# Order of the Vector engine's work within a step of the pipelined non-local attention kernel: residual addition against the low-part evacuation of the transposed probabilities

A Trainium2 kernel in raw Bass, reviewed for correctness before it was run.

## The reference

~~~python
import numpy as np
import jax
import jax.numpy as jnp
def _softmax(x, axis=-1):
    return jax.nn.softmax(x, axis=axis)
def _gelu(x):
    return jax.nn.gelu(x, approximate=True)
def _silu(x):
    return jax.nn.silu(x)
def _sigmoid(x):
    return jax.nn.sigmoid(x)
def _layernorm(x, axis=-1, eps=1e-05):
    m = jnp.mean(x, axis=axis, keepdims=True)
    v = jnp.var(x, axis=axis, keepdims=True)
    return (x - m) / jnp.sqrt(v + eps)
def _scatter_add(tgt, idx, src, axis=0):
    return tgt.at[idx].add(src)
def _segment_sum(src, seg, n):
    return jax.ops.segment_sum(src, seg, n)
kernel_name = 'mk_conv_seq_d1_conv_nchw256_r2_31b3e3'
def setup_inputs(seed: int=0):
    np.random.seed(seed)
    _w = jnp.asarray
    def _rec_inputs():
        import jax
        import jax.numpy as jnp
        _gk = jax.random.key(seed)
        x = 7.22e-05 + 1 * jax.random.normal(jax.random.fold_in(_gk, 1), (8, 128, 32, 32), jnp.float32)
        return x
    x = _rec_inputs()
    def _L0_conv_setup():
        import jax, jax.numpy as jnp
        import numpy as np
        BN_EPS = 1e-05
        key = jax.random.key(seed)
        ks = jax.random.split(key, 8)
        B, C, H, W = (8, 128, 32, 32)
        Ci = 64
        s_in = 1.0 / np.sqrt(C)
        s_int = 1.0 / np.sqrt(Ci)
        return {'x': jax.random.normal(ks[0], (B, C, H, W), jnp.float32), 'w_g': jax.random.normal(ks[1], (Ci, C), jnp.float32) * s_in, 'b_g': jnp.zeros((Ci,), jnp.float32), 'w_theta': jax.random.normal(ks[2], (Ci, C), jnp.float32) * s_in, 'b_theta': jnp.zeros((Ci,), jnp.float32), 'w_phi': jax.random.normal(ks[3], (Ci, C), jnp.float32) * s_in, 'b_phi': jnp.zeros((Ci,), jnp.float32), 'w_out': jax.random.normal(ks[4], (C, Ci), jnp.float32) * s_int, 'b_out': jnp.zeros((C,), jnp.float32), 'bn_gamma': jnp.ones((C,), jnp.float32), 'bn_beta': jnp.zeros((C,), jnp.float32), 'bn_mean': jnp.zeros((C,), jnp.float32), 'bn_var': jnp.ones((C,), jnp.float32)}
    _L0_conv_all = _L0_conv_setup()
    _L0_conv_in = {k: v for k, v in _L0_conv_all.items() if k in ('w_g', 'b_g', 'w_theta', 'b_theta', 'w_phi', 'b_phi', 'w_out', 'b_out', 'bn_gamma', 'bn_beta', 'bn_mean', 'bn_var')}
    del _L0_conv_all
    return {'x': x, 'L0_conv_w_g': _L0_conv_in['w_g'], 'L0_conv_b_g': _L0_conv_in['b_g'], 'L0_conv_w_theta': _L0_conv_in['w_theta'], 'L0_conv_b_theta': _L0_conv_in['b_theta'], 'L0_conv_w_phi': _L0_conv_in['w_phi'], 'L0_conv_b_phi': _L0_conv_in['b_phi'], 'L0_conv_w_out': _L0_conv_in['w_out'], 'L0_conv_b_out': _L0_conv_in['b_out'], 'L0_conv_bn_gamma': _L0_conv_in['bn_gamma'], 'L0_conv_bn_beta': _L0_conv_in['bn_beta'], 'L0_conv_bn_mean': _L0_conv_in['bn_mean'], 'L0_conv_bn_var': _L0_conv_in['bn_var']}
def reference(x, L0_conv_w_g, L0_conv_b_g, L0_conv_w_theta, L0_conv_b_theta, L0_conv_w_phi, L0_conv_b_phi, L0_conv_w_out, L0_conv_b_out, L0_conv_bn_gamma, L0_conv_bn_beta, L0_conv_bn_mean, L0_conv_bn_var):
    import jax
    import jax.numpy as jnp
    def _L0_conv_ref(x, w_g, b_g, w_theta, b_theta, w_phi, b_phi, w_out, b_out, bn_gamma, bn_beta, bn_mean, bn_var):
        import jax, jax.numpy as jnp
        import numpy as np
        BN_EPS = 1e-05
        B, C, H, W = x.shape
        Ci = w_g.shape[0]
        N = H * W
        g = (jnp.einsum('bchw,oc->bhwo', x, w_g) + b_g).reshape(B, N, Ci)
        theta = (jnp.einsum('bchw,oc->bhwo', x, w_theta) + b_theta).reshape(B, N, Ci)
        phi = (jnp.einsum('bchw,oc->bohw', x, w_phi) + b_phi[:, None, None]).reshape(B, Ci, N)
        att = jax.nn.softmax(jnp.einsum('bnc,bcm->bnm', theta, phi), axis=-1)
        y = jnp.einsum('bnm,bmc->bnc', att, g).reshape(B, H, W, Ci)
        out = jnp.einsum('bhwc,oc->bohw', y, w_out) + b_out[:, None, None]
        inv = bn_gamma / jnp.sqrt(bn_var + BN_EPS)
        out = out * inv[:, None, None] + (bn_beta - bn_mean * inv)[:, None, None]
        return x + out
    def _gn(v, G=32, eps=1e-05):
        B_, C_, H_, W_ = v.shape
        g = v.reshape(B_, G, C_ // G, H_, W_)
        m = jnp.mean(g, axis=(2, 3, 4), keepdims=True)
        s = jnp.var(g, axis=(2, 3, 4), keepdims=True)
        return ((g - m) / jnp.sqrt(s + eps)).reshape(v.shape)
    def _ln_c(v, eps=1e-06):
        m = jnp.mean(v, axis=1, keepdims=True)
        s = jnp.var(v, axis=1, keepdims=True)
        return (v - m) / jnp.sqrt(s + eps)
    def _ln_t(v, eps=1e-05):
        m = jnp.mean(v, axis=-1, keepdims=True)
        s = jnp.var(v, axis=-1, keepdims=True)
        return (v - m) / jnp.sqrt(s + eps)
    def _to_tokens(v):
        B_, C_, H_, W_ = v.shape
        return v.reshape(B_, C_, H_ * W_).transpose(0, 2, 1)
    def _from_tokens(t, like):
        B_, C_, H_, W_ = like.shape
        return t.transpose(0, 2, 1).reshape(B_, C_, H_, W_)
    x = _L0_conv_ref(x, L0_conv_w_g, L0_conv_b_g, L0_conv_w_theta, L0_conv_b_theta, L0_conv_w_phi, L0_conv_b_phi, L0_conv_w_out, L0_conv_b_out, L0_conv_bn_gamma, L0_conv_bn_beta, L0_conv_bn_mean, L0_conv_bn_var)
    return x
_drawn_inputs = setup_inputs
def setup_inputs(seed=0):
    import zlib
    import numpy as np
    out = dict(_drawn_inputs(seed))
    spreads = {'L0_conv_b_g': (0.0, 0.1),
     'L0_conv_b_theta': (0.0, 0.1),
     'L0_conv_b_phi': (0.0, 0.1),
     'L0_conv_b_out': (0.0, 0.1),
     'L0_conv_bn_gamma': (1.0, 0.2),
     'L0_conv_bn_beta': (0.0, 0.1),
     'L0_conv_bn_mean': (0.0, 0.1),
     'L0_conv_bn_var': (1.0, 0.2)}
    factors = {}
    for name, (base, spread) in spreads.items():
        noise = np.random.default_rng([zlib.crc32(name.encode()), seed]).standard_normal(out[name].shape)
        drawn = base * np.exp(spread * noise) if base else spread * noise
        out[name] = jnp.asarray(drawn.astype(out[name].dtype))
    for name, factor in factors.items():
        out[name] = (out[name] * factor).astype(out[name].dtype)
    return out
~~~

## The kernel before

This version passed the check below.

~~~python
def build_nonlocal_attention(nc, x, w_tp_t, w_g_t, w_out_t, channel_vectors, out):
    from contextlib import ExitStack
    import concourse.bass as bass
    from concourse import mybir
    F32 = mybir.dt.float32
    F32R = mybir.dt.float32r
    F16 = mybir.dt.float16
    ALU = mybir.AluOpType
    ACT = mybir.ActivationFunctionType
    AX = mybir.AxisListType
    B, C, H, W = x.shape
    N = H * W
    CI = w_g_t.shape[1]
    P = 128
    BANK = 512
    EPS = 1e-5
    PROB_SCALE = 2.0 ** 15
    G_TOP = 2.0 ** 14
    G_LEAST = 1e-30
    MT = N // P
    TILES = B * MT
    HALF_TILES = BANK // P
    HALVES = TILES // HALF_TILES
    PER_IMAGE = N // BANK
    STEPS = 2 * MT
    LAG = 4
    FIRST_G_LATER = 3
    STACKS = 6
    PROB_RING = 4
    WARM_UP = 10
    LAST_PIECES = (slice(0, BANK - P), slice(BANK - P, BANK))
    FIRST_ORDER = ((0, 0), (1, 0), (1, 1), (0, 1))
    assert (C, CI, MT, PER_IMAGE, HALF_TILES) == (P, P // 2, 8, 2, 4) and B % 2 == 0
    x_v = x.rearrange("b c h w -> c b (h w)")
    out_v = out.rearrange("b c h w -> c b (h w)")
    with ExitStack() as ctx:
        def sbuf(name, shape, dt):
            return ctx.enter_context(nc.sbuf_tensor(name, shape, dt))
        def psum(name, shape, dt=F32):
            return ctx.enter_context(nc.psum_tensor(name, shape, dt))
        def sem(name):
            return ctx.enter_context(nc.semaphore(name))
        w_tp = sbuf("w_tp", [P, 4 * CI], F32)
        wg = sbuf("wg", [P, CI], F32)
        w_tp_hi = sbuf("w_tp_hi", [P, P], F32R)
        w_tp_lo = sbuf("w_tp_lo", [P, P], F32R)
        wout = sbuf("wout", [P, C + 1], F32)
        vec = sbuf("vec", [P, 8], F32)
        ident = sbuf("ident", [P, P], F32)
        warm = sbuf("warm", [P, P], F32)
        table_probe = sbuf("table_probe", [P, 1], F32)
        bn = sbuf("bn", [P, 8], F32)
        BIAS_TP, BIAS_TT, BIAS_PP, B_OUT, GAMMA, BETA, MEAN, VAR = (vec[:, i:i + 1] for i in range(8))
        VAR_EPS, STD, RSTD, INV, MEAN_INV, BETA_SHIFT, BIAS_SUM, SHIFT = (bn[:, i:i + 1] for i in range(8))
        x_in = [sbuf(f"x_in{i}", [P, N], F32) for i in range(2)]
        x_hi = sbuf("x_hi", [P, N], F32R)
        x_lo = sbuf("x_lo", [P, N], F32R)
        qk = sbuf("qk", [P, N], F32)
        hi = sbuf("hi", [P, N], F32R)
        lo = sbuf("lo", [P, N], F32R)
        theta_hl = [sbuf(f"theta_hl{i}", [P, N], F32R) for i in range(2)]
        phi_hh = [sbuf(f"phi_hh{i}", [P, N], F32R) for i in range(2)]
        phi_ll = [sbuf(f"phi_ll{i}", [P, N], F32R) for i in range(2)]
        g_channels = sbuf("g_channels", [P, BANK], F32)
        g_raw = sbuf("g_raw", [P, MT, CI], F32)
        g_scaled = sbuf("g_scaled", [P, MT, CI], F32)
        g_parts = [sbuf(f"g_parts{i}", [P, MT, 2 * CI], F16) for i in range(2)]
        g_peak = sbuf("g_peak", [P, 2], F32)
        g_peak_all = sbuf("g_peak_all", [P, 2], F32)
        g_unit = sbuf("g_unit", [P, 2], F32)
        g_factor = sbuf("g_factor", [P, 2], F32)
        y_unit = sbuf("y_unit", [P, 2], F32)
        resid = [sbuf(f"resid{i}", [P, N], F32) for i in range(2)]
        probs = [sbuf(f"probs{i}", [P, N], F32) for i in range(PROB_RING)]
        neg_max = sbuf("neg_max", [P, STEPS], F32)
        row_sum = sbuf("row_sum", [P, STEPS], F32)
        inv_sum = sbuf("inv_sum", [P, STEPS], F32)
        pt_hi = [sbuf(f"pt_hi{i}", [P, MT, BANK], F16) for i in range(2)]
        pt_lo = [sbuf(f"pt_lo{i}", [P, MT, BANK], F16) for i in range(2)]
        y_norm = sbuf("y_norm", [P, BANK], F32)
        ps_scores = [psum(f"ps_scores{i}", [P, N]) for i in range(2)]
        ps_flip = [psum(f"ps_flip{i}", [P, BANK]) for i in range(2)]
        ps_y = psum("ps_y", [P, BANK])
        ps_misc = psum("ps_misc", [P, BANK])
        w_tp_in = sem("w_tp_in")
        w_g_in = sem("w_g_in")
        w_out_in = sem("w_out_in")
        vectors_in = sem("vectors_in")
        x_arrived = [[sem(f"x_arrived{i}{c}") for c in range(PER_IMAGE)] for i in range(2)]
        stacked = [sem(f"stacked{i}") for i in range(2)]
        stored = [sem(f"stored{i}") for i in range(2)]
        ident_zero = sem("ident_zero")
        ident_ready = sem("ident_ready")
        warm_ready = sem("warm_ready")
        bn_step = sem("bn_step")
        bn_std = sem("bn_std")
        g_bias_ready = sem("g_bias_ready")
        shift_ready = sem("shift_ready")
        first_proj = sem("first_proj")
        first_hi = sem("first_hi")
        first_lo = sem("first_lo")
        w_hi_ready = sem("w_hi_ready")
        w_lo_ready = sem("w_lo_ready")
        x_hi_ready = sem("x_hi_ready")
        x_lo_ready = sem("x_lo_ready")
        proj_ready = sem("proj_ready")
        proj_out = sem("proj_out")
        hi_ready = sem("hi_ready")
        lo_ready = sem("lo_ready")
        g_ready = sem("g_ready")
        g_channels_out = sem("g_channels_out")
        g_flipped = sem("g_flipped")
        g_out = sem("g_out")
        g_peak_ready = sem("g_peak_ready")
        g_peak_everywhere = sem("g_peak_everywhere")
        g_unit_ready = sem("g_unit_ready")
        g_factor_ready = sem("g_factor_ready")
        g_hi_ready = sem("g_hi_ready")
        g_scaled_ready = sem("g_scaled_ready")
        g_split = sem("g_split")
        resid_ready = sem("resid_ready")
        scores_ready = sem("scores_ready")
        max_ready = sem("max_ready")
        probs_ready = sem("probs_ready")
        flipped = sem("flipped")
        pt_hi_ready = sem("pt_hi_ready")
        pt_lo_ready = sem("pt_lo_ready")
        y_ready = sem("y_ready")
        inv_sum_ready = sem("inv_sum_ready")
        probs_scaled = sem("probs_scaled")
        y_unit_ready = sem("y_unit_ready")
        y_scaled = sem("y_scaled")
        conv_ready = sem("conv_ready")
        result_ready = sem("result_ready")
        block = ctx.enter_context(nc.Block())
        def tile_at(it, k):
            return it * STEPS + k
        def half_at(it, k):
            return it * (STEPS // HALF_TILES) + k // HALF_TILES
        def image_at(it, k):
            return it * (STEPS // MT) + k // MT
        def exists(index, count):
            return not isinstance(index, int) or 0 <= index < count
        def wait(eng, semaphore, value):
            if not isinstance(value, int) or value > 0:
                eng.wait_ge(semaphore, value)
        def tile_is(it, k, t):
            return isinstance(it, int) and tile_at(it, k) == t
        def is_first(image):
            return isinstance(image, int) and image == 0
        def g_step(image, j):
            return j + FIRST_G_LATER if is_first(image) else j
        def run_steps(eng, step, head=MT):
            turns = (TILES - head - MT) // STEPS
            for k in range(head):
                step(0, k)
            with eng.Fori(0, turns) as it:
                for k in range(head, head + STEPS):
                    step(it, k)
            for k in range(head, TILES - turns * STEPS + LAG):
                step(turns, k)
        @block.sync
        def _(sp):
            def load_x(b, r):
                for c in range(PER_IMAGE):
                    cols = slice(c * BANK, (c + 1) * BANK)
                    src = x_v[:, b, cols] if isinstance(b, int) else x_v[:, bass.ds(b, 1), cols]
                    sp.dma_start(x_in[r][:, cols], src).then_inc(x_arrived[r][c], 16)
            load_x(0, 0)
            sp.dma_start(wg[:, :], w_g_t).then_inc(w_g_in, 16)
            sp.dma_start(wout[0:CI, :], w_out_t).then_inc(w_out_in, 16)
            sp.dma_start(wout[CI:P, :], w_out_t).then_inc(w_out_in, 16)
            load_x(1, 1)
            def store(it, k):
                h = half_at(it, k)
                if not exists(h, HALVES):
                    return
                part = (k // HALF_TILES) % PER_IMAGE
                ring = (k // MT) % 2
                sp.wait_ge(result_ready, h + 1)
                cols = slice(part * BANK, (part + 1) * BANK)
                dst = out_v[:, image_at(it, k), cols] if isinstance(h, int) else \
                    out_v[:, bass.ds(image_at(it, k), 1), cols]
                sp.dma_start(dst, resid[ring][:, cols]).then_inc(stored[ring], 16)
            def restack(target, to, source, start, r):
                sp.dma_start(target[to:to + CI, :].bitcast(F32),
                             source[start:start + CI, :].bitcast(F32)).then_inc(stacked[r], 16)
            def image(it, k):
                b, r = image_at(it, k), (k // MT) % 2
                store(it, k - 2 * MT + HALF_TILES)
                if exists(b + 2, B):
                    sp.wait_ge(g_ready, b + 1)
                    sp.wait_ge(resid_ready, b + 1)
                    load_x(b + 2, r)
                if exists(b + 1, B):
                    sp.wait_ge(hi_ready, b + 1)
                    restack(theta_hl[1 - r], 0, hi, 0, 1 - r)
                    restack(phi_hh[1 - r], 0, hi, CI, 1 - r)
                    restack(phi_hh[1 - r], CI, hi, CI, 1 - r)
                store(it, k - MT)
                if exists(b + 1, B):
                    sp.wait_ge(lo_ready, 2 * b + 2)
                    restack(theta_hl[1 - r], CI, lo, 0, 1 - r)
                    restack(phi_ll[1 - r], 0, lo, CI, 1 - r)
                    restack(phi_ll[1 - r], CI, lo, CI, 1 - r)
            image(0, 0)
            image(0, MT)
            with sp.Fori(1, B // 2 - 1) as it:
                image(it, 0)
                image(it, MT)
            image(B // 2 - 1, 0)
            image(B // 2 - 1, MT)
            store(B // 2, -2 * MT + HALF_TILES)
            store(B // 2, -MT)
            for n, piece in enumerate(LAST_PIECES):
                sp.wait_ge(result_ready, HALVES + n)
                cols = slice(N - BANK + piece.start, N - BANK + piece.stop)
                sp.dma_start(out_v[:, B - 1, cols], resid[1][:, cols]).then_inc(stored[1], 16)
            sp.wait_ge(stored[0], 16 * HALVES // 2)
            sp.wait_ge(stored[1], 16 * (HALVES // 2 + 1))
        @block.gpsimd
        def _(pool):
            nc.gpsimd.memset(ident[:, :], 0.0).then_inc(ident_zero, 1)
            pool.wait_ge(ident_zero, 1)
            nc.gpsimd.affine_select(out=ident[:, :], in_=ident[:, :], compare_op=ALU.not_equal, fill=1.0,
                                    base=0, pattern=[[-1, P]], channel_multiplier=1).then_inc(ident_ready, 1)
            level = pool.alloc_register("level")
            def hold(semaphore, value):
                if not isinstance(value, int):
                    pool.reg_mov(level, value)
                    pool.wait_ge(ident_ready, 1)
                    pool.wait_ge(semaphore, level)
                elif value > 0:
                    pool.wait_ge(semaphore, value)
            def step(it, k):
                b, j, r = image_at(it, k), k % MT, k // MT % 2
                t = tile_at(it, k - 1)
                if exists(t, TILES):
                    p = probs[(k - 1) % PROB_RING]
                    at = (k - 1) % STEPS
                    hold(inv_sum_ready, t + 1)
                    nc.gpsimd.tensor_scalar(out=p[:, :], in0=p[:, :], scalar1=inv_sum[:, at:at + 1],
                                            scalar2=1.0, op0=ALU.mult, op1=ALU.mult).then_inc(probs_scaled, 1)
                if tile_is(it, k, 1):
                    spread_peak(0, 0)
                if j == g_step(b, 0) and exists(b, B):
                    hold(g_factor_ready, b + 1)
                    nc.gpsimd.tensor_scalar(out=g_parts[r][:, :, 0:CI], in0=g_raw[:, :, :],
                                            scalar1=g_factor[:, r:r + 1], scalar2=1.0,
                                            op0=ALU.mult, op1=ALU.mult).then_inc(g_hi_ready, 1)
                    nc.gpsimd.tensor_scalar(out=g_scaled[:, :, :], in0=g_raw[:, :, :],
                                            scalar1=g_factor[:, r:r + 1], scalar2=1.0,
                                            op0=ALU.mult, op1=ALU.mult).then_inc(g_scaled_ready, 1)
                if j == g_step(b, 1) and exists(b, B):
                    hold(g_hi_ready, b + 1)
                    hold(g_scaled_ready, b + 1)
                    nc.gpsimd.tensor_tensor(g_parts[r][:, :, CI:2 * CI], g_scaled[:, :, :],
                                            g_parts[r][:, :, 0:CI], ALU.subtract).then_inc(g_split, 1)
                if j == 2 and exists(b + 1, B):
                    hold(proj_out, 2 * b + 2)
                    if exists(b - 1, B) or not isinstance(b, int):
                        hold(stacked[r], it * 16 * STACKS + 16 * STACKS * ((k // MT + 1) // 2))
                    nc.gpsimd.tensor_scalar(out=hi[:, :], in0=qk[:, :], scalar1=1.0, scalar2=0.0,
                                            op0=ALU.mult, op1=ALU.add).then_inc(hi_ready, 1)
                if j in (3, 4) and exists(b + 1, B):
                    cols = slice((j - 3) * BANK, (j - 2) * BANK)
                    hold(hi_ready, b + 1)
                    nc.gpsimd.tensor_tensor(lo[:, cols], qk[:, cols], hi[:, cols].bitcast(F32),
                                            ALU.subtract).then_inc(lo_ready, 1)
                if j == 5 and exists(b + 2, B):
                    hold(g_ready, b + 2)
                    split_x(it * 16 + 16 * (k // STEPS + 2), r, 0)
                if j in (6, 7) and exists(b + 2, B):
                    split_x(b + 2, r, j - 5)
                if j == 1 and exists(b, B):
                    hold(shift_ready, 1)
                    for c in range(PER_IMAGE):
                        hold(x_arrived[r][c], it * 16 + 16 * (k // STEPS + 1))
                    hold(stored[r], it * 16 * PER_IMAGE + 16 * PER_IMAGE * (k // STEPS))
                    nc.gpsimd.tensor_scalar(out=resid[r][:, :], in0=x_in[r][:, :], scalar1=SHIFT, scalar2=1.0,
                                            op0=ALU.add, op1=ALU.mult).then_inc(resid_ready, 1)
                if j == 7 and exists(b + 1, B):
                    spread_peak(b + 1, 1 - r)
            def split_x(count, r, part):
                if part == 0:
                    for c in range(PER_IMAGE):
                        hold(x_arrived[r][c], count)
                    nc.gpsimd.tensor_scalar(out=x_hi[:, :], in0=x_in[r][:, :], scalar1=1.0, scalar2=0.0,
                                            op0=ALU.mult, op1=ALU.add).then_inc(x_hi_ready, 1)
                else:
                    cols = slice((part - 1) * BANK, part * BANK)
                    hold(x_hi_ready, count)
                    nc.gpsimd.tensor_tensor(x_lo[:, cols], x_in[r][:, cols], x_hi[:, cols].bitcast(F32),
                                            ALU.subtract).then_inc(x_lo_ready, 1)
            def spread_peak(b, r):
                hold(g_peak_ready, b + 1)
                nc.gpsimd.partition_all_reduce(g_peak_all[:, r:r + 1], g_peak[:, r:r + 1], P,
                                               bass.bass_isa.ReduceOp.max).then_inc(g_peak_everywhere, 1)
            theta_phi = w_tp[:, CI:3 * CI]
            pool.wait_ge(w_tp_in, 16)
            nc.gpsimd.tensor_scalar(out=w_tp_hi[:, :], in0=theta_phi, scalar1=1.0, scalar2=0.0,
                                    op0=ALU.mult, op1=ALU.add).then_inc(w_hi_ready, 1)
            pool.wait_ge(w_hi_ready, 1)
            nc.gpsimd.tensor_tensor(w_tp_lo[:, :], theta_phi, w_tp_hi[:, :].bitcast(F32),
                                    ALU.subtract).then_inc(w_lo_ready, 1)
            split_x(16, 1, 0)
            split_x(1, 1, 1)
            split_x(1, 1, 2)
            run_steps(pool, step, head=STEPS)
        @block.scalar
        def _(act):
            def evacuate_g(b, source, target):
                wait(act, g_split, b)
                nc.scalar.activation(target, source, ACT.Copy).then_inc(g_out, 1)
            def scale_y(h, r, source, cols):
                act.wait_ge(y_ready, h + 1)
                nc.scalar.activation(y_norm[:, cols], source, ACT.Copy,
                                     scale=y_unit[:, r:r + 1]).then_inc(y_scaled, 1)
            act.dma_start(w_tp[:, :], w_tp_t).then_inc(w_tp_in, 16)
            act.dma_start(vec[:, :], channel_vectors).then_inc(vectors_in, 16)
            act.wait_ge(bn_step, 1)
            nc.scalar.activation(STD, VAR_EPS, ACT.Sqrt).then_inc(bn_std, 1)
            act.wait_ge(bn_std, 1)
            nc.scalar.activation(table_probe[:, :], STD, ACT.Exp)
            for n, (is_phi, c) in enumerate(FIRST_ORDER):
                cols = slice(c * BANK, (c + 1) * BANK)
                target, bias = ((theta_hl[0], BIAS_TT), (phi_hh[0], BIAS_PP))[is_phi]
                act.wait_ge(first_proj, n + 1)
                nc.scalar.activation(target[:, cols], ps_scores[1 - is_phi][:, cols], ACT.Identity,
                                     bias=bias).then_inc(first_hi, 1)
            act.wait_ge(g_ready, 1)
            evacuate_g(0, ps_flip[0][:, :], g_raw[:, :, :].rearrange("p t c -> p (t c)"))
            def step(it, k):
                image, j = image_at(it, k), k % MT
                if j in (1, 2) and exists(image + 1, B):
                    c = j - 1
                    act.wait_ge(proj_ready, 2 * image + c + 1)
                    wait(act, lo_ready, 2 * image)
                    nc.scalar.activation(qk[:, c * BANK:(c + 1) * BANK], ps_misc[:, :], ACT.Identity,
                                         bias=BIAS_TP).then_inc(proj_out, 1)
                h = half_at(it, k - 10)
                if j % HALF_TILES == 2 and exists(h, HALVES - 2):
                    act.wait_ge(y_unit_ready, image_at(it, k - 10) + 1)
                    scale_y(h, (k - 10) // MT % 2, ps_y[:, :], slice(0, BANK))
                if tile_is(it, k, TILES + 1):
                    scale_y(HALVES - 2, 1, ps_y[:, :], slice(0, BANK))
                if j == 4 and exists(image + 1, B):
                    act.wait_ge(g_ready, image + 2)
                    nc.scalar.activation(g_channels[:, :], ps_misc[:, :], ACT.Copy).then_inc(g_channels_out, 1)
                if j == 5 and exists(image + 1, B):
                    act.wait_ge(g_flipped, image + 1)
                    evacuate_g(image + 1, ps_misc[:, :].rearrange("p (a c i) -> p a c i", c=PER_IMAGE, i=CI),
                               g_raw[:, :, :].rearrange("p (c a) i -> p a c i", c=PER_IMAGE))
                t = tile_at(it, k - 2)
                if exists(t, TILES):
                    slot, ring = (k - 2) % HALF_TILES, (k - 2) // HALF_TILES % 2
                    if slot == 0:
                        wait(act, y_ready, half_at(it, k - 2) - 1)
                    for c in range(2):
                        act.wait_ge(flipped, 2 * t + c + 1)
                        nc.scalar.activation(
                            pt_hi[ring][:, c * HALF_TILES:(c + 1) * HALF_TILES, slot * P:(slot + 1) * P],
                            ps_flip[c][:, :].rearrange("p (a n) -> p a n", n=P),
                            ACT.Copy, scale=PROB_SCALE).then_inc(pt_hi_ready, 1)
                t = tile_at(it, k)
                if exists(t, TILES):
                    act.wait_ge(max_ready, t + 1)
                    wait(act, flipped, 2 * (t - PROB_RING) + 2)
                    nc.scalar.activation(probs[k % PROB_RING][:, :], ps_scores[k % 2][:, :], ACT.Exp,
                                         bias=neg_max[:, k % STEPS:k % STEPS + 1],
                                         accum_out=row_sum[:, k % STEPS:k % STEPS + 1]).then_inc(probs_ready, 1)
            run_steps(act, step)
            act.wait_ge(conv_ready, HALVES - 1)
            scale_y(HALVES - 1, 1, ps_y[:, LAST_PIECES[0]], LAST_PIECES[0])
            scale_y(HALVES, 1, ps_scores[0][:, 0:P], LAST_PIECES[1])
        @block.vector
        def _(dve):
            nc.vector.memset(warm[:, :], 0.0).then_inc(warm_ready, 1)
            dve.wait_ge(vectors_in, 16)
            nc.vector.tensor_scalar(out=VAR_EPS, in0=VAR, scalar1=EPS, scalar2=None,
                                    op0=ALU.add).then_inc(bn_step, 1)
            dve.wait_ge(bn_std, 1)
            nc.vector.reciprocal(RSTD, STD).then_inc(bn_step, 1)
            dve.wait_ge(bn_step, 2)
            nc.vector.tensor_tensor(INV, GAMMA, RSTD, ALU.mult).then_inc(bn_step, 1)
            dve.wait_ge(bn_step, 3)
            nc.vector.tensor_tensor(MEAN_INV, MEAN, INV, ALU.mult).then_inc(bn_step, 1)
            dve.wait_ge(bn_step, 4)
            nc.vector.tensor_tensor(BETA_SHIFT, BETA, MEAN_INV, ALU.subtract).then_inc(bn_step, 1)
            for n, (is_phi, c) in enumerate(FIRST_ORDER):
                cols = slice(c * BANK, (c + 1) * BANK)
                high, target, bias, rows = ((theta_hl[0], theta_hl[0], BIAS_TT, slice(CI, P)),
                                            (phi_hh[0], phi_ll[0], BIAS_PP, slice(0, P)))[is_phi]
                dve.wait_ge(first_hi, n + 1)
                nc.vector.scalar_tensor_tensor(out=target[rows, cols], in0=ps_scores[1 - is_phi][rows, cols],
                                               scalar=bias[rows, :], in1=high[rows, cols].bitcast(F32),
                                               op0=ALU.add, op1=ALU.subtract).then_inc(first_lo, 1)
            def peak_of_g(b, r):
                dve.wait_ge(g_out, b + 1)
                wait(dve, g_peak_everywhere, b - 1)
                nc.vector.tensor_reduce(out=g_peak[:, r:r + 1], in_=g_raw[:, :, :], op=ALU.max, axis=AX.XY,
                                        apply_absolute_value=True).then_inc(g_peak_ready, 1)
            def row_maximum(t, k):
                dve.wait_ge(scores_ready, t + 1)
                nc.vector.tensor_reduce(out=neg_max[:, k % STEPS:k % STEPS + 1], in_=ps_scores[k % 2][:, :],
                                        op=ALU.max, axis=AX.X, negate=True).then_inc(max_ready, 1)
            def add_residual(h, target, source):
                dve.wait_ge(conv_ready, h + 1)
                nc.vector.scalar_tensor_tensor(out=target, in0=source, scalar=INV, in1=target,
                                               op0=ALU.mult, op1=ALU.add).then_inc(result_ready, 1)
            row_maximum(0, 0)
            dve.wait_ge(g_bias_ready, 1)
            nc.vector.tensor_tensor(BIAS_SUM, ps_flip[1][:, 0:1], B_OUT, ALU.add).then_inc(bn_step, 1)
            dve.wait_ge(bn_step, 6)
            nc.vector.scalar_tensor_tensor(out=SHIFT, in0=BIAS_SUM, scalar=INV, in1=BETA_SHIFT,
                                           op0=ALU.mult, op1=ALU.add).then_inc(shift_ready, 1)
            def step(it, k):
                image, j = image_at(it, k), k % MT
                t = tile_at(it, k - 1)
                if exists(t, TILES):
                    at = (k - 1) % STEPS
                    dve.wait_ge(probs_ready, t + 1)
                    nc.vector.reciprocal(inv_sum[:, at:at + 1], row_sum[:, at:at + 1]).then_inc(inv_sum_ready, 1)
                h = half_at(it, k - 11)
                if j % HALF_TILES == 3 and exists(h, HALVES - 2):
                    ring, part = (k - 11) // MT % 2, (k - 11) // HALF_TILES % PER_IMAGE
                    dve.wait_ge(resid_ready, image_at(it, k - 11) + 1)
                    add_residual(h, resid[ring][:, part * BANK:(part + 1) * BANK], ps_misc[:, :])
                if tile_is(it, k, 1):
                    peak_of_g(0, 0)
                if j == 6 and exists(image + 1, B):
                    peak_of_g(image + 1, (k // MT + 1) % 2)
                if j == (2 if is_first(image) else 0) and exists(image, B):
                    r = k // MT % 2
                    dve.wait_ge(g_peak_everywhere, image + 1)
                    nc.vector.tensor_scalar(out=g_unit[:, r:r + 1], in0=g_peak_all[:, r:r + 1],
                                            scalar1=G_LEAST, scalar2=1.0 / G_TOP,
                                            op0=ALU.max, op1=ALU.mult).then_inc(g_unit_ready, 1)
                    dve.wait_ge(g_unit_ready, image + 1)
                    nc.vector.reciprocal(g_factor[:, r:r + 1], g_unit[:, r:r + 1]).then_inc(g_factor_ready, 1)
                    nc.vector.tensor_scalar(out=y_unit[:, r:r + 1], in0=g_unit[:, r:r + 1],
                                            scalar1=1.0 / PROB_SCALE, scalar2=None,
                                            op0=ALU.mult).then_inc(y_unit_ready, 1)
                t = tile_at(it, k - 2)
                if exists(t, TILES):
                    slot, ring = (k - 2) % HALF_TILES, (k - 2) // HALF_TILES % 2
                    for c in range(2):
                        where = (slice(None), slice(c * HALF_TILES, (c + 1) * HALF_TILES),
                                 slice(slot * P, (slot + 1) * P))
                        dve.wait_ge(pt_hi_ready, 2 * t + c + 1)
                        nc.vector.scalar_tensor_tensor(
                            out=pt_lo[ring][where], in0=ps_flip[c][:, :].rearrange("p (a n) -> p a n", n=P),
                            scalar=PROB_SCALE, in1=pt_hi[ring][where],
                            op0=ALU.mult, op1=ALU.subtract).then_inc(pt_lo_ready, 1)
                t = tile_at(it, k + 1)
                if exists(t, TILES):
                    row_maximum(t, k + 1)
            run_steps(dve, step)
            dve.wait_ge(resid_ready, B)
            add_residual(HALVES - 2, resid[1][:, 0:BANK], ps_misc[:, :])
            add_residual(HALVES - 1, resid[1][:, BANK:N - P], ps_scores[1][:, 0:BANK - P])
            add_residual(HALVES, resid[1][:, N - P:N], ps_scores[0][:, BANK:BANK + P])
        @block.tensor
        def _(pe):
            def project(weights, c, r, arrived, target, done):
                pe.wait_ge(x_arrived[r][c], arrived)
                nc.tensor.matmul(target, weights, x_in[r][:, c * BANK:(c + 1) * BANK],
                                 start=True, stop=True).then_inc(done, 1)
            def first_g(tiles):
                for m in tiles:
                    last = nc.tensor.matmul(ps_flip[0][:, m * CI:(m + 1) * CI], x_in[0][:, m * P:(m + 1) * P],
                                            wg[:, :], start=True, stop=True)
                return last
            def scores(t, it, k):
                r, cols = k // MT % 2, slice(k % MT * P, (k % MT + 1) * P)
                if k % MT == 0 and not (isinstance(t, int) and t == 0):
                    pe.wait_ge(stacked[r], it * 16 * STACKS + 16 * STACKS * ((k // MT + 1) // 2))
                if isinstance(t, int) and t < 2:
                    pe.wait_ge(first_lo, (len(FIRST_ORDER) - 1, len(FIRST_ORDER))[t])
                wait(pe, probs_ready, t - 1)
                for n, phi in enumerate((phi_hh[r], phi_ll[r])):
                    for c in range(PER_IMAGE):
                        cc = slice(c * BANK, (c + 1) * BANK)
                        last = nc.tensor.matmul(ps_scores[k % 2][:, cc], theta_hl[r][:, cols], phi[:, cc],
                                                start=(n == 0), stop=(n == 1))
                last.then_inc(scores_ready, 1)
            def weighted_sum(quarters, ring, r, target, to, cols):
                g = g_parts[r]
                for quarter in quarters:
                    for m in (2 * quarter, 2 * quarter + 1):
                        nc.tensor.matmul(target[:, to], g[:, m, :], pt_hi[ring][:, m, cols],
                                         start=(m == 0), stop=False, skip_group_check=True)
                    for side in range(2):
                        m = 2 * quarter + side
                        last = nc.tensor.matmul(target[side * CI:(side + 1) * CI, to], g[:, m, 0:CI],
                                                pt_lo[ring][:, m, cols], start=False, stop=(m >= MT - 2),
                                                skip_group_check=True)
                if quarters[-1] == HALF_TILES - 1:
                    last.then_inc(y_ready, 1)
            def convolve(h, target, cols):
                pe.wait_ge(y_scaled, h + 1)
                nc.tensor.matmul(target, wout[:, 0:C], y_norm[:, cols],
                                 start=True, stop=True).then_inc(conv_ready, 1)
            pe.wait_ge(warm_ready, 1)
            for _ in range(WARM_UP):
                nc.tensor.matmul(ps_y[:, 0:P], warm[:, :], warm[:, :], start=True, stop=True)
            pe.wait_ge(w_tp_in, 16)
            for is_phi, c in FIRST_ORDER:
                project(w_tp[:, 2 * CI * is_phi:2 * CI * (is_phi + 1)], c, 0, 16,
                        ps_scores[1 - is_phi][:, c * BANK:(c + 1) * BANK], first_proj)
            pe.wait_ge(w_g_in, 16)
            first_g(range(MT // 2))
            scores(0, 0, 0)
            first_g(range(MT // 2, MT)).then_inc(g_ready, 1)
            pe.wait_ge(w_out_in, 32)
            nc.tensor.matmul(ps_flip[1][:, 0:1], wout[0:CI, 0:C], wout[0:CI, C:C + 1],
                             start=True, stop=True).then_inc(g_bias_ready, 1)
            pe.wait_ge(ident_ready, 1)
            def step(it, k):
                image, j = image_at(it, k), k % MT
                t = tile_at(it, k - 2)
                if exists(t, TILES):
                    pe.wait_ge(probs_scaled, t + 1)
                    for c in range(2):
                        if isinstance(t, int) and t == 0:
                            pe.wait_ge(*((g_out, 1), (shift_ready, 1))[c])
                        wait(pe, pt_lo_ready, 2 * t + c - 1)
                        for a in range(HALF_TILES):
                            m = c * HALF_TILES + a
                            last = nc.tensor.transpose(ps_flip[c][:, a * P:(a + 1) * P],
                                                       probs[(k - 2) % PROB_RING][:, m * P:(m + 1) * P],
                                                       ident[:, :])
                        last.then_inc(flipped, 1)
                t = tile_at(it, k + 1)
                if exists(t, TILES):
                    scores(t, it, k + 1)
                image, j = image_at(it, k), k % MT
                more = exists(image + 1, B)
                if j in (0, 1) and more:
                    if j == 0:
                        if isinstance(image, int) and image == 0:
                            pe.wait_ge(w_lo_ready, 1)
                        pe.wait_ge(x_lo_ready, 2 * image + 2)
                    else:
                        pe.wait_ge(proj_out, 2 * image + 1)
                    cols = slice(j * BANK, (j + 1) * BANK)
                    for n, (w, xs) in enumerate(((w_tp_hi, x_hi), (w_tp_lo, x_hi), (w_tp_hi, x_lo))):
                        last = nc.tensor.matmul(ps_misc[:, :], w[:, :], xs[:, cols],
                                                start=(n == 0), stop=(n == 2))
                    last.then_inc(proj_ready, 1)
                h = half_at(it, k - 10)
                if j % HALF_TILES == 2 and exists(h, HALVES - 2):
                    if more:
                        pe.wait_ge(*((proj_out, 2 * image + 2) if j == 2 else (g_out, image + 2)))
                    else:
                        wait(pe, result_ready, h)
                    convolve(h, ps_misc[:, :], slice(0, BANK))
                if j == 3 and more:
                    wait(pe, proj_out, 2 * image + 2)
                    wait(pe, result_ready, 2 * image - 1)
                    for c in range(PER_IMAGE):
                        last = nc.tensor.matmul(ps_misc[c * CI:(c + 1) * CI, :], wg[:, :],
                                                x_in[(k // MT + 1) % 2][:, c * BANK:(c + 1) * BANK],
                                                start=True, stop=True, skip_group_check=True)
                    last.then_inc(g_ready, 1)
                if j == 4 and more:
                    pe.wait_ge(g_channels_out, image + 1)
                    for a in range(HALF_TILES):
                        last = nc.tensor.transpose(ps_misc[:, a * P:(a + 1) * P],
                                                   g_channels[:, a * P:(a + 1) * P], ident[:, :])
                    last.then_inc(g_flipped, 1)
                h, quarter = half_at(it, k - 6), (k - 6) % HALF_TILES
                if exists(h, HALVES - 2):
                    if quarter == 0:
                        pe.wait_ge(pt_lo_ready, 2 * HALF_TILES * h + 2 * HALF_TILES)
                        pe.wait_ge(g_split, image_at(it, k - 6) + 1)
                        wait(pe, y_scaled, h)
                    weighted_sum((quarter,), (k - 6) // HALF_TILES % 2, (k - 6) // MT % 2,
                                 ps_y, slice(0, BANK), slice(0, BANK))
                if tile_is(it, k, TILES - 2):
                    pe.wait_ge(pt_lo_ready, 2 * (TILES - HALF_TILES))
                    pe.wait_ge(g_split, B)
                    pe.wait_ge(y_scaled, HALVES - 2)
                for tile, quarters in ((TILES - 2, (0,)), (TILES - 1, (1, 2)), (TILES, (3,))):
                    if tile_is(it, k, tile):
                        weighted_sum(quarters, 0, 1, ps_y, slice(0, BANK), slice(0, BANK))
            run_steps(pe, step)
            whole = tuple(range(HALF_TILES))
            pe.wait_ge(result_ready, HALVES - 2)
            convolve(HALVES - 2, ps_misc[:, :], slice(0, BANK))
            pe.wait_ge(pt_lo_ready, 2 * TILES - 2)
            weighted_sum(whole, 1, 1, ps_y, LAST_PIECES[0], LAST_PIECES[0])
            pe.wait_ge(pt_lo_ready, 2 * TILES)
            pe.wait_ge(probs_ready, TILES)
            weighted_sum(whole, 1, 1, ps_scores[0], slice(0, P), LAST_PIECES[1])
            convolve(HALVES - 1, ps_scores[1][:, 0:BANK - P], LAST_PIECES[0])
            convolve(HALVES, ps_scores[0][:, BANK:BANK + P], LAST_PIECES[1])
def kernel(x, L0_conv_w_g, L0_conv_b_g, L0_conv_w_theta, L0_conv_b_theta, L0_conv_w_phi, L0_conv_b_phi,
           L0_conv_w_out, L0_conv_b_out, L0_conv_bn_gamma, L0_conv_bn_beta, L0_conv_bn_mean, L0_conv_bn_var):
    import concourse.bacc as bacc
    import numpy as np
    from concourse import mybir
    from concourse.bass_utils import run_bass_kernel_spmd
    def rows(*parts):
        return np.ascontiguousarray(np.stack([np.asarray(p) for p in parts], axis=1))
    theta, phi = np.asarray(L0_conv_w_theta), np.asarray(L0_conv_w_phi)
    w_tp_t = np.ascontiguousarray(np.concatenate([theta, theta, phi, phi]).T)
    w_g_t = np.ascontiguousarray(np.asarray(L0_conv_w_g).T)
    w_out_t = np.ascontiguousarray(np.concatenate([np.asarray(L0_conv_w_out).T,
                                                   np.asarray(L0_conv_b_g)[:, None]], axis=1))
    b_theta, b_phi = np.asarray(L0_conv_b_theta), np.asarray(L0_conv_b_phi)
    vectors = rows(np.concatenate([b_theta, b_phi]), np.concatenate([b_theta, b_theta]),
                   np.concatenate([b_phi, b_phi]), L0_conv_b_out, L0_conv_bn_gamma,
                   L0_conv_bn_beta, L0_conv_bn_mean, L0_conv_bn_var)
    arrays = {"x_in_dram": np.ascontiguousarray(x), "w_tp_t_dram": w_tp_t, "w_g_t_dram": w_g_t,
              "w_out_t_dram": w_out_t, "vectors_dram": vectors}
    nc = bacc.Bacc("TRN2", target_bir_lowering=False, num_devices=1)
    args = [nc.dram_tensor(name, a.shape, mybir.dt.from_np(a.dtype), kind="ExternalInput").ap()
            for name, a in arrays.items()]
    shape = arrays["x_in_dram"].shape
    out = nc.dram_tensor("out_dram", shape, mybir.dt.float32, kind="ExternalOutput").ap()
    build_nonlocal_attention(nc, *args, out)
    return run_bass_kernel_spmd(nc, [arrays], core_ids=[0]).results[0]["out_dram"]
~~~

## The change

The change reorders each Vector-engine step so that the low half of the transposed probabilities (`pt_lo`) is evacuated before the finished convolution is folded into the residual. The transposes in `ps_flip` wait for that evacuation, so serving it first should free those banks sooner and keep TensorE fed. The residual addition feeds only the store and the next use of `ps_misc`, so it moves later in the step, just before the next row maximum. All arithmetic and all semaphore counts stay the same.

~~~diff
--- before.py
+++ after.py
@@ -420,13 +420,8 @@
                 if exists(t, TILES):
                     at = (k - 1) % STEPS
                     dve.wait_ge(probs_ready, t + 1)
                     nc.vector.reciprocal(inv_sum[:, at:at + 1], row_sum[:, at:at + 1]).then_inc(inv_sum_ready, 1)
-                h = half_at(it, k - 11)
-                if j % HALF_TILES == 3 and exists(h, HALVES - 2):
-                    ring, part = (k - 11) // MT % 2, (k - 11) // HALF_TILES % PER_IMAGE
-                    dve.wait_ge(resid_ready, image_at(it, k - 11) + 1)
-                    add_residual(h, resid[ring][:, part * BANK:(part + 1) * BANK], ps_misc[:, :])
                 if tile_is(it, k, 1):
                     peak_of_g(0, 0)
                 if j == 6 and exists(image + 1, B):
                     peak_of_g(image + 1, (k // MT + 1) % 2)
@@ -451,8 +446,13 @@
                         nc.vector.scalar_tensor_tensor(
                             out=pt_lo[ring][where], in0=ps_flip[c][:, :].rearrange("p (a n) -> p a n", n=P),
                             scalar=PROB_SCALE, in1=pt_hi[ring][where],
                             op0=ALU.mult, op1=ALU.subtract).then_inc(pt_lo_ready, 1)
+                h = half_at(it, k - 11)
+                if j % HALF_TILES == 3 and exists(h, HALVES - 2):
+                    ring, part = (k - 11) // MT % 2, (k - 11) // HALF_TILES % PER_IMAGE
+                    dve.wait_ge(resid_ready, image_at(it, k - 11) + 1)
+                    add_residual(h, resid[ring][:, part * BANK:(part + 1) * BANK], ps_misc[:, :])
                 t = tile_at(it, k + 1)
                 if exists(t, TILES):
                     row_maximum(t, k + 1)
             run_steps(dve, step)
~~~

## The check

The check is the build for the chip, then a run in the instruction-level simulator with its race detector on. The run must end, and the outputs must be finite and agree with the reference within bounds. The ways it can end:

A. it passes
B. a data race: two accesses to the same memory (SBUF, PSUM or DRAM) that nothing orders, a PSUM bank conflict among them
C. a semaphore race: a wait that different increments can meet, or an increment or clear that is not ordered with a wait and can change what the wait sees
D. deadlock or hang: instructions wait on each other for ever, whether the build finds the cycle, the simulator stops, or the run times out
E. NaN or inf turns up in an output or on the way
F. wrong values: finite, but they differ from the reference by more than the check allows
G. a read of memory that was never written or still holds another tile's data, or an access out of bounds
H. the build refuses the kernel: no space, an operand or instruction that the hardware rules do not allow, or a check of the builder such as low-precision accumulation
I. the chip stops the program with an error

## The review, before the run

`add_residual` runs only at j = 3 and j = 7. `peak_of_g` and the `g_unit` group run at other values of j (or at tiles 1 and 2, where no half exists yet). The move therefore crosses only the two `pt_lo` instructions of the same step. Two questions follow: does DVE now wait in a cycle, and did any engine use `pt_lo_ready` as evidence that the residual add was done?

**Deadlock.** At j = 3 of image i, PE waits `wait(pe, result_ready, 2 * image - 1)`. DVE now reaches that add after `pt_lo` of tile k-2. That needs ACT's `pt_hi`, which needs `flipped`, and PE issues those transposes at the start of the same step, before its wait. At j = 7 the add needs `conv_ready` 2i, which PE raises at j = 6. There is no cycle.

**Counts.** Each increment still occurs once, in the same per-semaphore order. The tail waits (`result_ready, HALVES - 2` and so on) are unchanged.

**`pt_lo` and `pt_hi` reuse.** ACT waits `y_ready, half_at(it, k - 2) - 1` at slot 0, and DVE waits `pt_hi_ready`. This does not depend on the moved code.

**`resid`.** DVE waits `resid_ready`. The stores wait `result_ready`, and Pool's refill waits `stored[r]`. Safe.

**`y_unit` and `g_factor`.** They are rewritten at j = 0, which is still after the j = 7 add in DVE order. Safe.

**`ps_scores`.** `probs_ready, t - 1` covers both ACT's read and the earlier row maximum. Safe.

**`ps_misc`.** This is one bank shared by projection, convolution, g and g's transposes. Its hand-overs include:
- j = 2 convolution: waits `proj_out`. Safe.
- j = 3 g matmuls: wait `result_ready, 2 * image - 1`. Safe.
- j = 4 transposes: wait `g_channels_out`. Safe.
- j = 6 convolution: waits `g_out, image + 2`. Safe.
- Image 7: the convolutions wait `result_ready, h`. Safe.
- j = 0 projection after the j = 7 residual add: there is no `result_ready` wait here.

Take the last hand-over at k = 16 (image 2, j = 0). At step 15 DVE reads `ps_misc` for h = half_at(4) = 1, raising `result_ready` to 2. At step 16 PE overwrites `ps_misc` with the projection for image 3. Before that write, PE has waited on the following:
- `probs_scaled` 15: goes back through Pool to `inv_sum_ready` 15, the reciprocal at the top of DVE step 15, before the add.
- `pt_lo_ready` up to 2·14 = 28: the second `pt_lo` of tile 13, done in DVE step 15.
- `probs_ready` 16 in `scores(17)`: exp of tile 15, whose maximum ended DVE step 14.
- `x_lo_ready` 6: Pool at step 15, which again reaches only `inv_sum_ready` 15.

In the old order the add preceded tile 13's `pt_lo`, so `wait(pe, pt_lo_ready, 2 * t + c - 1)` at c = 1 proved the read complete. In the new order the add follows both `pt_lo` instructions, and 28 can be reached while it is pending.

The next DVE signals are `result_ready` 2 and `max_ready` 17. PE sees the latter only through `probs_ready` 17, which this projection does not require. The SP path does not close the gap either. The `stacked` count used for image 2 depends on `result_ready` 1, not 2.

So DVE's read and PE's `start=True` write of the same bank are unordered at k = 16, 24, 32, 40 and 48. The Trainium skill's PSUM page says that two engines on one bank and quadrant at once raise a collision error, and that the hardware does not arbitrate.

Timing probably hides it. After the `pt_lo` signal PE still has four transposes and four score matmuls to run, while the 512-column add starts at once. Values would likely stay right, but a race detector needs an ordering edge and there is none.

**Numerics, shapes and initialisation** are unchanged.

The least trusted place is the j = 0 projection into `ps_misc`.

Chances: A 0.10, B 0.84, C 0.01, D 0.02, E 0.005, F 0.01, G 0.005, H 0.005, I 0.005.

Forecast: B

## The result

The version failed with a data race.

~~~text
PsumBankConflict: PSUM bank conflict (core 0): PE WRITE(ps_misc) and the earlier DVE READ(ps_misc) both use PSUM bank 7, partitions 0-31, and nothing orders them: the earlier instruction is DVE instruction #82 and engine PE is only synchronized with DVE instructions through #81. Two engines may not access one 2048-byte PSUM bank within the same 32-partition quadrant at the same time, reads included and whether or not their bytes overlap (here partitions 0-127 on DVE and 0-127 on PE): the bank is one single-ported RAM per partition and the hardware does not arbitrate. On trn2 the NEFF runs to completion and NRT reports TRAINIUM_NC_ERROR_TYPE_PSUM_COLLISION (NRT_EXEC_COMPLETED_WITH_ERR, code 1004), a colliding read can return corrupted data and a colliding Activation or DVE write is mostly dropped; measured for every pairing of a PE write, an Activation read or write and a DVE read or write in one block, clean across quadrants and across banks. Order the two with a semaphore wait, or put them on different banks. (neuron-cc's scheduler fences such pairs, in a pass concourse does not run; Tile serializes the accesses to each PSUM bank.)
Prior Instruction I-1380 : DVE TensorScalarPtr wait:S[conv_ready]>=R[DVE_tmp_1377] out=[dt.float32@resid0_set+512:[[1024, 128], [1, 512]]] in=[dt.float32@ps_misc_set:[[512, 128], [1, 512]], dt.float32@bn_set+3:[[8, 128], [1, 1]], dt.float32@resid0_set+512:[[1024, 128], [1, 512]]] op0=AluOpType.mult reverse0=False op1=AluOpType.add reverse1=False apply_transpose=False is_tensor_scalar_addr=False is_scalar_tensor_tensor=True is_tensor_tensor_scan=False negate_second_output=False  update:S[result_ready]++1
Current Instruction I-2108 :  PE Matmult wait:S[x_lo_ready]>=R[PE_tmp_2105] out=[dt.float32@ps_misc_set:[[512, 128], [1, 512]]] in=[dt.float32r@x_hi_set:[[1024, 128], [1, 512]], dt.float32r@w_tp_hi_set:[[128, 128], [1, 128]]] start_tensor_calc=True stop_tensor_calc=False tile_size=(128, 128) tile_position=(0, 0) 
~~~

## The repair

A later version passed the same check. Against the failing version:

~~~diff
--- before.py
+++ after.py
@@ -27,7 +27,7 @@
     FIRST_G_LATER = 3
     STACKS = 6
     PROB_RING = 4
-    WARM_UP = 10
+    WARM_UP = 3
     LAST_PIECES = (slice(0, BANK - P), slice(BANK - P, BANK))
     FIRST_ORDER = ((0, 0), (1, 0), (1, 1), (0, 1))
     assert (C, CI, MT, PER_IMAGE, HALF_TILES) == (P, P // 2, 8, 2, 4) and B % 2 == 0
@@ -421,6 +421,11 @@
                     at = (k - 1) % STEPS
                     dve.wait_ge(probs_ready, t + 1)
                     nc.vector.reciprocal(inv_sum[:, at:at + 1], row_sum[:, at:at + 1]).then_inc(inv_sum_ready, 1)
+                h = half_at(it, k - 11)
+                if j % HALF_TILES == 3 and exists(h, HALVES - 2):
+                    ring, part = (k - 11) // MT % 2, (k - 11) // HALF_TILES % PER_IMAGE
+                    dve.wait_ge(resid_ready, image_at(it, k - 11) + 1)
+                    add_residual(h, resid[ring][:, part * BANK:(part + 1) * BANK], ps_misc[:, :])
                 if tile_is(it, k, 1):
                     peak_of_g(0, 0)
                 if j == 6 and exists(image + 1, B):
@@ -447,11 +452,6 @@
                             out=pt_lo[ring][where], in0=ps_flip[c][:, :].rearrange("p (a n) -> p a n", n=P),
                             scalar=PROB_SCALE, in1=pt_hi[ring][where],
                             op0=ALU.mult, op1=ALU.subtract).then_inc(pt_lo_ready, 1)
-                h = half_at(it, k - 11)
-                if j % HALF_TILES == 3 and exists(h, HALVES - 2):
-                    ring, part = (k - 11) // MT % 2, (k - 11) // HALF_TILES % PER_IMAGE
-                    dve.wait_ge(resid_ready, image_at(it, k - 11) + 1)
-                    add_residual(h, resid[ring][:, part * BANK:(part + 1) * BANK], ps_misc[:, :])
                 t = tile_at(it, k + 1)
                 if exists(t, TILES):
                     row_maximum(t, k + 1)
~~~

## Which parts matter

Each of these was run through the same check:

- only the part of the repair at lines 30 to 30 (from `WARM_UP = 10`) of the failing version: failed with a data race, as before
- only the part of the repair at lines 424 to 424 (from `if tile_is(it, k, 1):`) of the failing version: failed with a data race ("PsumBankConflict: PSUM bank conflict (core 0): DVE READ(ps_misc) and the earlier PE WRITE(ps_misc) both use PSUM bank 7, partitions 0-31, and nothing orders them: the earlier instruction is PE instruction #195 and engine DVE is only synchronized with PE instructions through #190. Two engines may not access one 2048-byte PSUM bank within the same 32-partition quadrant at the same time, reads included and whether or not their bytes overlap (here partitions 0-63 on PE and 0-127 on DVE): the bank is one single-ported RAM per partition and the hardware does n")
- only the part of the repair at lines 450 to 454 (from `h = half_at(it, k - 11)`) of the failing version: deadlocked ("DeadlockException: Deadlock detected! / simulate(): machine quiescent with 24 timeline(s) still parked — deadlock: /   core 0 I-1309: parked on SemWait { wait: SyncWait { sync_type: semaphore, id: 146, ant_name: Some("pt_hi_ready"), wait_mode: sem_ge_reg, wait_value: None, wait_reg: Some("DVE_tmp_1306") }, receive_overhead_ns: 7 }")
- the repair without its part at lines 30 to 30 (from `WARM_UP = 10`) of the failing version: passed the check
- the repair without its part at lines 424 to 424 (from `if tile_is(it, k, 1):`) of the failing version: deadlocked ("DeadlockException: Deadlock detected! / simulate(): machine quiescent with 24 timeline(s) still parked — deadlock: /   core 0 I-1309: parked on SemWait { wait: SyncWait { sync_type: semaphore, id: 146, ant_name: Some("pt_hi_ready"), wait_mode: sem_ge_reg, wait_value: None, wait_reg: Some("DVE_tmp_1306") }, receive_overhead_ns: 7 }")
- the repair without its part at lines 450 to 454 (from `h = half_at(it, k - 11)`) of the failing version: failed with a data race ("PsumBankConflict: PSUM bank conflict (core 0): DVE READ(ps_misc) and the earlier PE WRITE(ps_misc) both use PSUM bank 7, partitions 0-31, and nothing orders them: the earlier instruction is PE instruction #188 and engine DVE is only synchronized with PE instructions through #183. Two engines may not access one 2048-byte PSUM bank within the same 32-partition quadrant at the same time, reads included and whether or not their bytes overlap (here partitions 0-63 on PE and 0-127 on DVE): the bank is one single-ported RAM per partition and the hardware does n")

## Why

The fault is the new place of `add_residual` in the Vector step: it now follows both `pt_lo` instructions. `ps_misc` is one PSUM bank shared by the projection, the convolution and the g work. For the projection at j = 0, PE has no wait on the residual add that read the bank at the previous j = 7. Its ordering came only from DVE's queue order combined with `wait(pe, pt_lo_ready, 2 * t + c - 1)`.

Take steps 15 and 16 (`it` = 0, k = 15 and 16). DVE step 15 evacuates tile 13, which brings `pt_lo_ready` to 28, and adds half 1 from `ps_misc`. PE step 16 transposes tile 14, and for c = 1 it waits for 2·14 + 1 − 1 = 28. In the earlier order the add preceded both `pt_lo` instructions, so 28 proved the read done. In the failing order 28 can be reached while the add is pending.

PE's other waits reach no later DVE instruction. `probs_scaled` 15 goes back to the reciprocal at the top of step 15. `probs_ready` 16 goes back to the row maximum of step 14.

The tool's numbers agree. Counting the Vector instructions from the `memset` of `warm`, from one, the setup ends at 13, step 7 at 45, step 11 at 65 and step 14 at 78. Step 15 is then the reciprocal 79, the `pt_lo` pair 80 and 81, and the add 82. The message says PE is synchronized "through #81" and the earlier access is "#82". The add writes `resid0_set+512` (ring 0, part 1, as at k = 15). The matmul takes `w_tp_hi` and the first half of `x_hi` with `start_tensor_calc=True`, which is the j = 0 projection.

The repair puts the add back before the `pt_lo` pair. Both parts of that move are needed, and the runs of single parts show it:

- With only the early add inserted, the add runs twice. The first raises `result_ready`, so PE's g matmuls at j = 3 may write while the second copy reads. Counting PE instructions with ten warm-up matmuls, step 11's last transpose is #190 and its first g matmul is #195, on partitions 0-63, as the message says. With three warm-up matmuls the same pair appears as #183 and #188, seven lower.
- With only the late add removed, no add is left inside the steps. By the code, PE stops in step 11 at `wait(pe, result_ready, 2 * image - 1)`, which asks for 1. ACT's step 12 then waits for `g_ready` 3 ahead of its `pt_hi` work, and DVE's step 12 waits for `pt_hi_ready`. The remaining adds come after `run_steps(dve, step)`, so DVE never reaches them. The message names only the `pt_hi_ready` wait; the rest is read from the code.

`WARM_UP = 3` has nothing to do with it. Alone it fails as before, and without it the repair passes.

The move is a cure: it restores a real order through DVE's in-order queue and a semaphore that PE waits on. The order remains implicit, however. A direct one would keep the new placement and let PE wait at j = 0 for `result_ready` of `2 * image - 2` before the projection (not run).

The evidence does not settle whether the later trips, at steps 24, 32, 40 and 48, would be reported too, though the same arithmetic applies. It also does not settle whether the reordering saved any time.

## On a chip

It could do harm if the two accesses overlap: the Trainium skill's PSUM page says the bank is not arbitrated, so a PE write against a VectorE read in one bank and quadrant ends with status 1004 and can corrupt the read. Whether they overlap in practice is not shown. The add is next in DVE's queue, while PE still has four transposes and four score matmuls before the projection, so timing may hide it.

## The review in hindsight

The forecast was right, and so was the mechanism. The deciding step was to list the hand-overs of `ps_misc` one by one, the j = 0 projection among them, and to find that "there is no `result_ready` wait here" for j = 0. It then worked out with numbers what each PE wait at k = 16 proves: "28 can be reached while it is pending." The tool names the same pair, with #81 as the second `pt_lo` and #82 as the add.

Its list of further unordered steps (24 to 48) follows from the same arithmetic, but only one report is shown, so they are not confirmed.

One safe line is terse but holds. For `y_unit` and `g_factor` it cites DVE order after the j = 7 add. The add reads neither, but it waits for `conv_ready`, which PE raises after its wait on `y_scaled`, so ACT's `scale_y` has read `y_unit` by then. That `scale_y` waits for `y_ready`, and the weighted sum behind it waits for `g_split`, which Pool raises after its reads of `g_factor`.

## What to carry to other kernels

When an instruction moves past another on the same engine, check who waits on the semaphore of the one it passed. That wait may have been the only proof that the moved instruction was done with a shared bank. For each next writer of a shared PSUM bank, find the last instruction of the reading engine that its waits reach, by number. If an order is needed, prefer a wait on the reader's own completion semaphore to one that holds only because of queue order.
